# A change to a kernel

A Trainium2 kernel in raw Bass. Each change is traced through the code before it is run; then its result is given, and at the end why.

## The inputs

The reference program's inputs, by name, type and shape:

~~~text
x: float32 [4, 256, 256]
ctx_2048: float32 [4, 256, 256]
L0_attn_Wq: float32 [256, 2048]
L0_attn_Wk: float32 [256, 512]
L0_attn_Wv: float32 [256, 512]
L0_attn_Wo: float32 [2048, 256]
L0_attn_gq: float32 [128]
L0_attn_gk: float32 [128]
L0_xattn_Wq: float32 [256, 256]
L0_xattn_bq: float32 [256]
L0_xattn_Wkv: float32 [256, 512]
L0_xattn_bkv: float32 [512]
L0_xattn_Wp: float32 [256, 256]
L0_xattn_bp: float32 [256]
L0_ffn_w1: float32 [682, 256]
L0_ffn_w3: float32 [682, 256]
L0_ffn_w2: float32 [256, 682]
~~~

## The kernel

This version passes the check below. Parts that the changes do not touch are left out, as marked.

~~~python
from contextlib import ExitStack
import numpy as np
import concourse.bass as bass
from concourse import mybir
F32 = mybir.dt.float32
F32R = mybir.dt.float32r
BF16 = mybir.dt.bfloat16
F16 = mybir.dt.float16
U16 = mybir.dt.uint16
ALU = mybir.AluOpType
ACT = mybir.ActivationFunctionType
AX = mybir.AxisListType
P = 128
def build(nc, ctx, x, ctx_2048, Wq, Wk, Wv, Wo, gq, gk, xWq, xbq, xWkv, xbkv, xWp, xbp, w1, w3, w2, out):
    B, S, D = x.shape
    T = B * S // P
    KT = D // P
    HD = P
    H = Wq.shape[1] // HD
    KV = Wk.shape[1] // HD
    REP = H // KV
    QT = S // P
    PAIRS = H // 2
    UNITS = QT * PAIRS
    NU = B * UNITS
    PREPS = B * PAIRS
    BIG = -1.0e30
    def sb(name, shape, dt):
        return ctx.enter_context(nc.sbuf_tensor(name, shape, dt))
    def pb(name, shape, dt):
        return ctx.enter_context(nc.psum_tensor(name, shape, dt))
    def sem(name):
        return ctx.enter_context(nc.semaphore(name))
    x_sb = sb("x_sb", [P, T, D], F32)
# ... lines 35 to 50 stand in the diff
    ST = PARTS * XD
    FH = w1.shape[0]
    FT = -(-FH // P)
# ... lines 54 to 60 left out
    w1_sb = sb("w1_sb", [P, FT, D], F32)
    w3_sb = sb("w3_sb", [P, FT, D], F32)
    w2_sb = sb("w2_sb", [P, KT, FT * P], F32)
    kv_sb = sb("kv_sb", [P, T, 2 * D], F32)
    vint = sb("vint", [P, T, D], BF16)
    w1T = sb("w1T", [P, KT, FT * P], BF16)
    w3T = sb("w3T", [P, KT, FT * P], BF16)
    with ExitStack() as selfmem:
        def sbs(name, shape, dt):
            return selfmem.enter_context(nc.sbuf_tensor(name, shape, dt))
        wo_sb = sbs("wo_sb", [P, H, D], F32)
        xnT_hi = sbs("xnT_hi", [P, KT, T * P], F32R)
# ... lines 73 to 88 stand in the diff
        v_sb = sbs("v_sb", [P, 2, QT, KV * HD], F32)
        pr = sbs("pr", [P, 4, 2, S], F32)
        negmax = sbs("negmax", [P, 4, 2], F32)
        ebias = sbs("ebias", [P, 4, 2], F32)
        esum = sbs("esum", [P, 4, 2], F32)
        rsum = sbs("rsum", [P, 4, 2], F32)
        pT = sbs("pT", [P, 2, 4 * P], F32)
        oT = sbs("oT", [P, H, S], F32)
    c_T = sb("c_T", [P, 2, KT, P], F32)
    kamax = sb("kamax", [P, 2, XH], F32)
    ksc = sb("ksc", [P, 2, XH], F32)
    krs = sb("krs", [P, 2, XH], F32)
    kd = sb("kd", [P, 2, D], F32)
    kint = sb("kint", [P, 2, D], F32)
    kf = sb("kf", [P, 2, D], F32)
    kr1 = sb("kr1", [P, 2, D], F32)
    kr2 = sb("kr2", [P, 2, D], F32)
    kst = sb("kst", [P, 2, XH, ST], BF16)
    kT6 = sb("kT6", [2 * ST, XH // 2, T * P], BF16)
    vab = sb("vab", [P, D], F32)
    vmx = sb("vmx", [P, D], F32)
    vsc = sb("vsc", [P, D], F32)
    vrs = sb("vrs", [P, D], F32)
    st2 = sb("st2", [P, 2, 6], F32)
# ... lines 113 to 118 left out
    qam = sb("qam", [P, XH], F32)
# ... lines 120 to 128 left out
    xsum = sb("xsum", [P, 2, XH], F32)
    xrs = sb("xrs", [P, XH], F32)
    zo = sb("zo", [P, D], F32)
    zv = sb("zv", [P, D], F32)
    zT = sb("zT", [P, KT, P], F32)
    wabs = sb("wabs", [P, 3], F32)
    wsc = sb("wsc", [P, 3], F32)
    whalf = sb("whalf", [P, 2, 3], F32)
    fac = sb("fac", [P, 1], F32)
    onesq = sb("onesq", [P, P], F32)
    wneg = sb("wneg", [P, FT * D], BF16)
    t1 = sb("t1", [P, FT, D], BF16)
    t3 = sb("t3", [P, FT, D], BF16)
    t2 = sb("t2", [P, KT, FT * P], BF16)
    w2T = sb("w2T", [P, FT, D], BF16)
    CH = 4
    st3 = sb("st3", [P, T, 6], F32)
# ... lines 146 to 154 left out
    ghi = sb("ghi", [P, FT, CH * P], F16)
    glo = sb("glo", [P, FT, CH * P], F16)
    big = [pb(f"big{i}", [P, 2, 512], F32) for i in range(2)]
# ... lines 158 to 192 stand in the diff
    s_bias = sem("s_bias")
    s_exp = sem("s_exp")
    s_rsum = sem("s_rsum")
# ... lines 196 to 200 left out
    s_x1 = sem("s_x1")
    s_out = sem("s_out")
    lx = {n: sem("lx_" + n) for n in ("ctx", "wkv", "xwq", "wp", "b", "w1", "w3", "w2")}
    (s_cT, s_kv, s_kq, s_kf, s_kp, s_kst, s_kstp, s_kT6, s_vab, s_vmx, s_vint, s_dstep, s_pstep, s_veps2, s_rstd2,
     s_x2n, s_x2T, s_qb, s_qst, s_qT6, s_xs, s_xmax, s_xbias, s_xexp, s_xtr, s_evD, s_evA, s_xpv, s_zo, s_zv, s_zT,
     s_y2, s_x2, s_misc, s_wpad, s_wtot, s_wbc, s_wtern, s_wtps, s_wT, s_veps3, s_rstd3, s_x3n, s_fT, s_x3hi, s_x3,
     s_h, s_sig, s_gs, s_gg, s_ghi, s_g, s_fy, s_yo) = (sem(n) for n in (
        "s_cT s_kv s_kq s_kf s_kp s_kst s_kstp s_kT6 s_vab s_vmx s_vint s_dstep s_pstep s_veps2 s_rstd2 "
# ... lines 209 to 230 stand in the diff
    cpro = [("cT", 0)]
    for t in range(T):
# ... lines 233 to 254 stand in the diff
        if n % 8 in ON_ACT:
            eng.wait_ge(s_evA, a)
        else:
            eng.wait_ge(s_evD, n + 1 - a)
    ps_x = [big[0], big[1]]
    ps_y = [bank[0], bank[1]]
    ps_z = bank[2]
    ps_m = bank[3]
# ... lines 263 to 282 left out
    HB = FT * P
    LN255 = float(np.log(255.0))
    GS = 16.0
    ROUND = 12582912.0
    block = ctx.enter_context(nc.Block())
    xr = x.rearrange("b (q p) d -> p (b q) d", p=P)
# ... lines 289 to 310 stand in the diff
            n = v.shape[0]
            sp.dma_start(d[:, :], v.rearrange("(a n) -> a n", a=1).to_broadcast([P, n])).then_inc(lx["b"], 16)
        sp.dma_start(xwq_sb[:, :, :], xWq.rearrange("(k p) n -> p k n", p=P)).then_inc(lx["xwq"], 16)
        sp.dma_start(wp_sb[:, :, :], xWp.rearrange("(k p) n -> p k n", p=P)).then_inc(lx["wp"], 16)
        sp.wait_ge(s_wpad, 3)
        full = FH // P
        for n, d, v in (("w1", w1_sb, w1), ("w3", w3_sb, w3)):
            sp.dma_start(d[:, 0:full, :], v[0:full * P, :].rearrange("(j p) d -> p j d", p=P)).then_inc(lx[n], 16)
            sp.dma_start(d[0:FH - full * P, full, :], v[full * P:FH, :]).then_inc(lx[n], 16)
        sp.dma_start(w2_sb[:, :, 0:FH], w2.rearrange("(k p) h -> p k h", p=P)).then_inc(lx["w2"], 16)
        for t in range(T):
            sp.wait_ge(s_yo, t + 1)
            sp.dma_start(outr[:, t, :], x_sb[:, t, :]).then_inc(s_out, 16)
        sp.wait_ge(s_out, 16 * T)
    @block.gpsimd
    def _(pool):
# ... lines 327 to 411 stand in the diff
        pool.wait_ge(s_x1, T)
        pool.memset(onesq[:, :], 1.0).then_inc(s_wpad, 1)
        pool.memset(qst[:, :, :, :], 0.0).then_inc(s_qpad, 1)
# ... lines 415 to 419 left out
        def heads(ap):
            return ap.rearrange("p (h d) -> p h d", h=XH)
        def k_parts(t):
# ... lines 423 to 432 left out
            pool.tensor_tensor(kst[:, i, :, 2 * XD:3 * XD], r1, kst[:, i, :, XD:2 * XD], ALU.subtract).then_inc(s_kp, 1)
# ... lines 434 to 437 left out
        def ln2_pow(t):
            pool.wait_ge(s_veps2, t + 1)
            pool.tensor_tensor(rstd2[:, t % 2, :], veps2[:, t % 2, :], mhalf[:, 0:1], ALU.pow).then_inc(s_rstd2, 1)
        def x_bias(n):
# ... lines 442 to 445 left out
            pool.tensor_scalar(xbias[:, n % 4, :], xmax[:, n % 4, :], qsc[:, t % 2, h:h + 1], LN255,
                               ALU.mult, ALU.add).then_inc(s_xbias, 1)
        def z_scale(t):
# ... lines 449 to 451 left out
            pool.tensor_tensor(zv[:, :], zo[:, :], vsc[:, :], ALU.mult).then_inc(s_zv, 1)
        def add_bp(t):
            pool.wait_ge(s_y2, t + 1)
            pool.tensor_tensor(x_sb[:, t, :], x_sb[:, t, :], bp_sb[:, :], ALU.add).then_inc(s_x2, 1)
# ... lines 456 to 468 left out
        pool.tensor_tensor(rstd3[:, :], veps3[:, :], mhalf[:, 0:T], ALU.pow).then_inc(s_rstd3, 1)
        for m in range(T // CH * FT):
            pool.wait_ge(s_ghi, m + 1)
            if m >= FT:
                pool.wait_ge(s_fy, (m // FT) * CH)
            pool.tensor_tensor(glo[:, m % FT, :], gg[:, m % 2, :], ghi[:, m % FT, :], ALU.subtract).then_inc(s_g, 1)
    @block.scalar
    def _(act):
        def x_hi(p):
# ... lines 478 to 489 stand in the diff
            if b >= 2:
                act.wait_ge(s_pv, UNITS * (b - 1))
            act.activation(v_sb[:, b % 2, i, :], ring_of(("V", t))[:, :], ACT.Copy).then_inc(s_v, 1)
        def q_copy(n):
            b, j = divmod(n, PAIRS)
            wait_full(act, ("Q", n))
            if b >= 2:
                act.wait_ge(s_scores, UNITS * (b - 1))
            act.activation(qT[:, b % 2, 2 * j:2 * j + 2, :],
                                ring_of(("Q", n))[:, :].rearrange("p (h n) -> p h n", h=2), ACT.Copy).then_inc(s_q, 1)
        def exps(s):
            b, qt, pair, K = unit(s)
# ... lines 502 to 504 left out
            for i in range(2):
                h = 2 * pair + i
                ins = act.activation(pr[:, s % 4, i, 0:K], ps_s[s % 3][:, i * K:(i + 1) * K], ACT.Exp,
                                     bias=ebias[:, s % 4, i:i + 1], scale=rq[:, b % 2, qt, h:h + 1],
# ... lines 509 to 517 stand in the diff
                exps(s - 1)
            for it in slots[s]:
                item(it)
        exps(NU - 1)
        act.wait_ge(s_x1, T)
        def kT6_copy(t):
            act.wait_ge(s_kstp, t + 1)
            act.activation(kT6[:, :, t * P:(t + 1) * P],
                           big[t % 2][0:2 * ST, 0, :].bitcast(BF16).rearrange("p (h n) -> p h n", h=XH // 2),
                           ACT.Copy).then_inc(s_kT6, 1)
        for t in range(T + 2):
            if t < T:
                wait_full(act, ("cT", t))
                if t >= 2:
                    wait_full(act, ("kv", t - 2))
                act.activation(c_T[:, t % 2, :, :], ring_of(("cT", t))[:, 0:D].rearrange("p (k n) -> p k n", k=KT),
                               ACT.Copy).then_inc(s_cT, 1)
            if t >= 2:
                kT6_copy(t - 2)
        def x2T_copy(t):
# ... lines 538 to 540 left out
            act.activation(x2T[:, :, :], ps_m[:, 0:D].rearrange("p (k n) -> p k n", k=KT), ACT.Copy).then_inc(s_x2T, 1)
        def qT6_copy(t, half):
            misc_wait(act, (f"qs{half}", t))
            if t >= 2:
                act.wait_ge(s_xs, XH * (t - 1))
            act.activation(qT6[:, t % 2, half * 8:half * 8 + 8, :],
                           ps_m[0:2 * ST, :].bitcast(BF16).rearrange("p (h n) -> p h n", h=8), ACT.Copy).then_inc(s_qT6, 1)
        def zT_copy(t):
# ... lines 549 to 551 left out
            act.activation(zT[:, :, :], ps_m[:, 0:D].rearrange("p (k n) -> p k n", k=KT), ACT.Copy).then_inc(s_zT, 1)
        def x_exp(n):
# ... lines 554 to 559 left out
            act.activation(lev[:, n % 3, :], ps_x[n % 2][:, :, :].rearrange("p a b -> p (a b)"), ACT.Exp,
                           bias=xbias[:, n % 4, :], scale=qsc[:, t % 2, h:h + 1],
                           accum_out=xsum[:, t % 2, h:h + 1]).then_inc(s_xexp, 1)
        def levT_copy_act(n):
# ... lines 564 to 566 left out
            act.activation(levT[:, n % 4, :], ps_y[n % 2][:, :].bitcast(U16), ACT.Copy).then_inc(s_evA, 1)
# ... lines 568 to 584 left out
        for c in range(T // CH):
            for p in range(c * CH // 2, (c + 1) * CH // 2):
                act.wait_ge(s_fT, p + 1)
                act.activation(x3hi[:, :, 2 * p * P:(2 * p + 2) * P], bank[p % 2][:, :].rearrange("p (k n) -> p k n", k=KT),
                               ACT.Copy).then_inc(s_x3hi, 1)
            for j in range(FT):
                m = c * FT + j
# ... lines 592 to 595 left out
                act.activation(sig[:, m % 2, :], big[m % 2][:, 0, :], ACT.Sigmoid, scale=wsc[:, 0:1]).then_inc(s_sig, 1)
                act.wait_ge(s_gg, m + 1)
                if m >= FT:
                    act.wait_ge(s_fy, c * CH)
# ... lines 600 to 623 stand in the diff
                              ALU.subtract, ALU.mult).then_inc(s_xn, 1)
        def x_lo(p):
            it = ("xT", p)
            dve.wait_ge(s_xhi, p + 1)
# ... lines 628 to 642 stand in the diff
            wait_full(dve, it)
            dve.wait_ge(s_gqk, 1)
            if b >= 2:
# ... lines 646 to 657 stand in the diff
            dve.tensor_tensor(x_sb[:, t, :], ring_of(it)[:, 0:D], x_sb[:, t, :], ALU.add).then_inc(s_x1, 1)
        def maxes(s):
            b, qt, pair, K = unit(s)
            dve.wait_ge(s_scores, s + 1)
            if s >= 4:
                dve.wait_ge(s_bias, s - 3)
            dve.tensor_reduce(negmax[:, s % 4, :], ps_s[s % 3][:, 0:2 * K].rearrange("p (h k) -> p h k", h=2),
                              AX.X, ALU.max, negate=True).then_inc(s_max, 1)
# ... lines 666 to 672 stand in the diff
                              ALU.mult).then_inc(s_bias, 1)
        def recips(s):
            dve.wait_ge(s_exp, s + 1)
# ... lines 676 to 678 left out
        def pT_copy(s):
            b, qt, pair, K = unit(s)
# ... lines 681 to 683 left out
            dve.tensor_copy(pT[:, s % 2, 0:2 * K], ps_t[:, 0:2 * K]).then_inc(s_pT, 1)
        def oT_copy(s):
            b, qt, pair, K = unit(s)
            dve.wait_ge(s_pv, s + 1)
            if b:
                dve.wait_ge(s_full, turn["Y", (b - 1) * QT + qt] + 1)
# ... lines 690 to 712 stand in the diff
                pT_copy(s - 2)
            if s < NU:
# ... lines 715 to 730 stand in the diff
            ins.then_inc(s_dstep, 1)
            return n_d[0]
        def after(n):
            dve.wait_ge(s_dstep, n)
        def heads(ap):
            return ap.rearrange("p (h d) -> p h d", h=XH)
        def scales(am, sc, rs, unit_):
            after(dstep(dve.tensor_scalar(sc, am, unit_, 1e-8, ALU.mult, ALU.max)))
            after(dstep(dve.reciprocal(rs, sc)))
        def kv_bias(t):
            wait_full(dve, ("kv", t))
            if t == 0:
                dve.wait_ge(lx["b"], 48)
            dve.tensor_tensor(kv_sb[:, t, :], ring_of(("kv", t))[:, :], bkv_sb[:, :], ALU.add).then_inc(s_kv, 1)
        def k_quant(t):
            i = t % 2
            dve.wait_ge(s_kv, t + 1)
# ... lines 748 to 753 left out
            dve.tensor_scalar(kint[:, i, :], kd[:, i, :], ROUND, ROUND, ALU.add, ALU.subtract).then_inc(s_kf, 1)
# ... lines 755 to 758 left out
        dve.tensor_reduce(vab[:, :], v_all.rearrange("p t d -> p d t"), AX.X, ALU.max, apply_absolute_value=True).then_inc(s_vab, 1)
# ... lines 760 to 762 left out
        dve.tensor_scalar(vint[:, :, :], v_all, ROUND, ROUND, ALU.add, ALU.subtract).then_inc(s_vint, 1)
# ... lines 764 to 766 left out
        def ln2_b(t):
            after(mark["st"])
            after(dstep(dve.bn_aggr(mv2[:, t % 2, :], st2[:, t % 2, :])))
            dve.tensor_scalar(veps2[:, t % 2, :], mv2[:, t % 2, 1:2], 1e-5, None, ALU.add).then_inc(s_veps2, 1)
        def ln2_c(t):
# ... lines 772 to 774 left out
            dve.tensor_scalar(x2n[:, :], x_sb[:, t, :], mv2[:, t % 2, 0:1], rstd2[:, t % 2, :],
                              ALU.subtract, ALU.mult).then_inc(s_x2n, 1)
        def q_bias(t):
            misc_wait(dve, ("q", t))
            dve.tensor_tensor(qb[:, :], ps_m[:, 0:D], bq_sb[:, :], ALU.add).then_inc(s_qb, 1)
# ... lines 780 to 782 left out
        def q_scales(t):
            after(mark["am"])
            if t >= 2:
                dve.wait_ge(s_xexp, XH * (t - 1))
# ... lines 787 to 790 left out
        def q_round(t):
# ... lines 792 to 796 left out
            for e in range(2):
                src = qd[:, :].rearrange("p (h e d) -> p h e d", e=2, d=XD)[:, :, e:e + 1, :].to_broadcast([P, XH // 2, PARTS, XD])
                dst = qst[:, :, e, e * ST:(e + 1) * ST].rearrange("p h (c d) -> p h c d", c=PARTS)
# ... lines 800 to 812 left out
        def z_out(t):
            dve.wait_ge(s_xexp, XH * (t + 1))
            after(dstep(dve.reciprocal(xrs[:, :], xsum[:, t % 2, :])))
            dve.wait_ge(s_xpv, XH * (t + 1))
            if t:
                dve.wait_ge(s_zv, t)
            dve.tensor_tensor(heads(zo[:, :]), heads(ps_z[:, 0:D]), xrs[:, :].unsqueeze(2).to_broadcast([P, XH, XD]),
                              ALU.mult).then_inc(s_zo, 1)
        def add_y2(t):
            misc_wait(dve, ("y2", t))
            dve.tensor_tensor(x_sb[:, t, :], ps_m[:, 0:D], x_sb[:, t, :], ALU.add).then_inc(s_y2, 1)
# ... lines 824 to 848 left out
        dve.wait_ge(lx["w1"], 32)
        dve.wait_ge(lx["w3"], 32)
        dve.wait_ge(lx["w2"], 16)
        for i, w in enumerate((w1_sb, w3_sb, w2_sb)):
            ins = dve.tensor_reduce(wabs[:, i:i + 1], w[:, :, :], AX.XY, ALU.add, apply_absolute_value=True).then_inc(s_wtot, 1)
        dve.wait_ge(s_wtps, 1)
        dve.tensor_scalar(wsc[:, :], bank[2][:, 0:3], 1.0 / (FH * D), None, ALU.mult).then_inc(s_wbc, 1)
# ... lines 856 to 860 left out
        for i, (w, q) in enumerate(((w1_sb, t1), (w3_sb, t3), (w2_sb, t2))):
            wf, qf = w[:, :, :].rearrange("p a b -> p (a b)"), q[:, :, :].rearrange("p a b -> p (a b)")
            after(dstep(dve.tensor_scalar(wneg[:, :], wf, whalf[:, 1, i:i + 1], None, ALU.is_lt)))
            dve.scalar_tensor_tensor(qf, wf, whalf[:, 0, i:i + 1], wneg[:, :], ALU.is_gt, ALU.subtract).then_inc(s_wtern, 1)
            dve.wait_ge(s_wtern, i + 1)
        for i in range(6):
            dve.wait_ge(s_wtps, 2 + i)
            src = bank[i % 2][:, :].bitcast(BF16)
            if i < 4:
                d = (w1T, w3T)[i // 2][:, i % 2, :]
                src = src[:, 0:HB]
            else:
                h0, h1 = ((0, 4), (4, FT))[i - 4]
                d = w2T[:, h0:h1, :]
                src = src[:, 0:(h1 - h0) * D].rearrange("p (a b) -> p a b", b=D)
            dve.tensor_copy(d, src).then_inc(s_wT, 1)
# ... lines 877 to 883 left out
        dve.tensor_scalar(veps3[:, :], mv3[:, :, 1], 1e-5, None, ALU.add).then_inc(s_veps3, 1)
        dve.wait_ge(s_rstd3, 1)
        for p in range(T // 2):
            for i in range(2):
# ... lines 888 to 890 left out
                dve.tensor_scalar(x3n[i][:, :], x_sb[:, t, :], mv3[:, t, 0:1], rstd3[:, t:t + 1],
                                  ALU.subtract, ALU.mult).then_inc(s_x3n, 1)
            dve.wait_ge(s_x3hi, p + 1)
            sl = slice(2 * p * P, (2 * p + 2) * P)
            dve.tensor_tensor(x3lo[:, :, sl], bank[p % 2][:, :].rearrange("p (k n) -> p k n", k=KT), x3hi[:, :, sl],
                              ALU.subtract).then_inc(s_x3, 1)
            if p == CH // 2 - 1 or p == T // 2 - 1:
                for j in range(FT):
# ... lines 899 to 902 left out
                    dve.scalar_tensor_tensor(gs[:, m % 2, :], big[m % 2][:, 0, :], 1.0 / GS, sig[:, m % 2, :],
                                             ALU.mult, ALU.mult).then_inc(s_gs, 1)
# ... lines 905 to 907 left out
                    dve.tensor_tensor(gg[:, m % 2, :], big[m % 2][:, 1, :], gs[:, m % 2, :], ALU.mult).then_inc(s_gg, 1)
                for t in range(2 * p + 2 - CH, 2 * p + 2):
                    dve.wait_ge(s_fy, t + 1)
                    dve.scalar_tensor_tensor(x_sb[:, t, :], bank[2 + t % 2][:, 0:D], fac[:, 0:1], x_sb[:, t, :],
# ... lines 912 to 918 stand in the diff
                for wp, xp in ((w_hi, xnT_hi), (w_hi, xnT_lo), (w_lo, xnT_hi)):
                    a, c = (wp, xp) if w_is_lhs else (xp, wp)
                    ins = pe.matmul(out_ap, a[:, k, lhs_cols], c[:, k, rhs_cols], start=(n == 0), stop=(n == 3 * KT - 1))
                    n += 1
            return ins
        def x_transpose(p):
            it = ("xT", p)
            wait_free(pe, it)
            pe.wait_ge(s_xn, 2 * p + 2)
            r = ring_of(it)
            for i in range(2):
                for k in range(KT):
                    o = k * 2 * P + i * P
                    ins = pe.transpose(r[:, o:o + P], xn[i][:, k * P:(k + 1) * P], identF[:, :])
            ins.then_inc(s_full, 1)
        def kv(it):
# ... lines 935 to 941 stand in the diff
            it = ("kT", t)
            wait_free(pe, it)
            pe.wait_ge(s_kn, t + 1)
            for h in range(KV):
                ins = pe.transpose(ring_of(it)[:, h * P:(h + 1) * P], kn[:, t % 2, h * HD:(h + 1) * HD], identF[:, :])
            ins.then_inc(s_full, 1)
        def q(n):
            it = ("Q", n)
# ... lines 950 to 971 stand in the diff
            b, qt = divmod(t, QT)
            pe.wait_ge(ld["wo"], 16)
            pe.wait_ge(s_oT, b * UNITS + (qt + 1) * PAIRS)
            for h in range(H):
                ins = pe.matmul(ring_of(it)[:, 0:D], oT[:, h, qt * P:(qt + 1) * P], wo_sb[:, h, :], start=(h == 0), stop=(h == H - 1))
            ins.then_inc(s_full, 1)
        def scores(s):
# ... lines 979 to 987 stand in the diff
                pe.matmul(o, qT[:, b % 2, h, qt * P:(qt + 1) * P], kT[:, b % 2, h // REP, 0:K], start=True, stop=True)
                ins = pe.matmul(ps_s[s % 3][:, i * K + qt * P:(i + 1) * K], identB[:, :], mask[:, :], start=False, stop=True,
                                skip_group_check=True)
            ins.then_inc(s_scores, 1)
        def transposes(s):
            b, qt, pair, K = unit(s)
# ... lines 994 to 1001 left out
        def pv(s):
            b, qt, pair, K = unit(s)
# ... lines 1004 to 1006 left out
            pe.wait_ge(s_v, QT * b + qt + 1)
            kvh = 2 * pair // REP
            for kb in range(qt + 1):
# ... lines 1010 to 1016 stand in the diff
            elif it[0] in "KV":
                kv(it)
            elif it[0] == "kT":
# ... lines 1020 to 1034 stand in the diff
            if 2 <= s < NU + 2:
                transposes(s - 2)
            for it in slots[s]:
# ... lines 1038 to 1045 stand in the diff
        def turn_k(t):
            pe.wait_ge(s_kp, t + 1)
            if t >= 2:
                pe.wait_ge(s_kT6, t - 1)
            dst = big[t % 2][0:2 * ST, 0, :].bitcast(BF16)
            for h in range(XH // 2):
                ins = pe.transpose(dst[:, h * P:(h + 1) * P], kst[:, t % 2, 2 * h:2 * h + 2, :].rearrange("p h d -> p (h d)"), identB[:, :])
            ins.then_inc(s_kstp, 1)
        for it in cpro:
# ... lines 1055 to 1059 left out
            else:
                pe.wait_ge(s_cT, t + 1)
                for k in range(KT):
                    ins = pe.matmul(ring_of(it)[:, :], c_T[:, t % 2, k, :], wkv_sb[:, k, :], start=(k == 0), stop=(k == KT - 1))
            ins.then_inc(s_full, 1)
# ... lines 1065 to 1068 left out
        def x_misc(it):
# ... lines 1070 to 1080 left out
            elif k_ in ("qs0", "qs1"):
                pe.wait_ge(s_qst, t + 1)
                h0 = 8 * int(k_[2])
                dst = ps_m[0:2 * ST, :].bitcast(BF16)
# ... lines 1085 to 1107 left out
        def x_turn(n):
# ... lines 1109 to 1111 left out
            dst = ps_y[n % 2][:, :].bitcast(BF16)
# ... lines 1113 to 1126 left out
        for it in misc[:4]:
# ... lines 1128 to 1146 left out
        for i in range(6):
            dst = bank[i % 2][:, :].bitcast(BF16)
            if i >= 2:
                pe.wait_ge(s_wT, i - 1)
            if i < 4:
                pe.wait_ge(s_wtern, i // 2 + 1)
                src = (t1, t3)[i // 2]
# ... lines 1154 to 1199 left out
def kernel(**inputs):
# ... lines 1201 to 1204 left out
    for name in _INS:
        a = np.ascontiguousarray(inputs[name])
        arrays[f"in_{name}"] = a
        args.append(nc.dram_tensor(f"in_{name}", a.shape, mybir.dt.from_np(a.dtype), kind="ExternalInput").ap())
# ... lines 1209 to 1213 left out
~~~

## The check

Each version is built for the chip and then run in the instruction-level simulator with its race detector on. The run must end, and the outputs must be finite and agree with the reference within bounds. A version can fail by a data race, a semaphore race, a deadlock, NaN or inf, wrong values, a read of memory that it has not written, or a refusal by the build. The simulator fills memory that was never written with NaN and refuses most reads of bytes that still belong to an earlier tile.

## Change 1, to the kernel above

~~~diff
--- before.py
+++ after.py
@@ -35,16 +35,15 @@
     identF = sb("identF", [P, P], F32)
     identB = sb("identB", [P, P], BF16)
     mask = sb("mask", [P, P], BF16)
-    ones = sb("ones", [P, 1], F32)
     mhalf = sb("mhalf", [P, QT * H], F32)
     gqk = sb("gqk", [P, 3], F32)
     NW = (H + 2 * KV) * HD
     with ExitStack() as early:
         def sb_early(name, shape, dt):
             return early.enter_context(nc.sbuf_tensor(name, shape, dt))
-        stage = [sb_early(f"stage{i}", [P, KT, 1024], F32) for i in range(2)]
         w_hi = sb_early("w_hi", [P, KT, NW], F32R)
         w_lo = sb_early("w_lo", [P, KT, NW], F32R)
+        stage = sb_early("stage", [P, KT, NW], F32)
     XH = 16
     XD = D // XH
     PARTS = 3
@@ -73,16 +72,13 @@
         xnT_lo = sbs("xnT_lo", [P, KT, T * P], F32R)
         st = sbs("st", [P, T, 6], F32)
         mv = sbs("mv", [P, T, 2], F32)
-        veps = sbs("veps", [P, T], F32)
         rstd = sbs("rstd", [P, T], F32)
         xn = [sbs(f"xn{i}", [P, D], F32) for i in range(2)]
         qT = sbs("qT", [P, 2, H, S], F32)
-        q2 = sbs("q2", [P, 2, 2, S], F32)
-        qms = sbs("qms", [P, QT, H], F32)
+        qss = sbs("qss", [P, 2, QT, H], F32)
         rq = sbs("rq", [P, 2, QT, H], F32)
-        kraw = sbs("kraw", [P, 2, KV * HD], F32)
-        k2 = sbs("k2", [P, KV * HD], F32)
-        kms = sbs("kms", [P, 2, KV], F32)
+        k_sq = sbs("k_sq", [P, KV, HD], BF16)
+        kss = sbs("kss", [P, 2, KV], F32)
         rk = sbs("rk", [P, 2, KV], F32)
         kn = sbs("kn", [P, 2, KV * HD], F32)
         kT = sbs("kT", [P, 2, KV, S], F32)
@@ -158,35 +154,30 @@
     bank = [pb(f"bank{i}", [P, 512], F32) for i in range(4)]
     ps_s = [big[0][:, 0, :], big[0][:, 1, :], big[1][:, 0, :]]
     ps_t = big[1][:, 1, :]
-    ring = [bank[0], bank[1]]
+    ring = [bank[0], bank[1], bank[3]]
     ps_o = bank[2]
-    ps_r = bank[3]
-    ld = {n: sem("ld_" + n) for n in ("x0", "x1", "w0", "w1", "w2", "g", "wo")}
+    ld = {n: sem("ld_" + n) for n in ("x0", "x1", "w0", "w1", "w2", "w3", "w4", "w5", "g", "wo")}
     s_qpad = sem("s_qpad")
     s_const = sem("s_const")
     s_whi = sem("s_whi")
     s_wlo = sem("s_wlo")
+    s_wloP = sem("s_wloP")
+    s_eps = sem("s_eps")
+    s_qss = sem("s_qss")
     s_st = sem("s_st")
     s_mv = sem("s_mv")
-    s_veps = sem("s_veps")
     s_rstd = sem("s_rstd")
     s_xn = sem("s_xn")
     s_gqk = sem("s_gqk")
     s_full = sem("s_full")
     s_xhi = sem("s_xhi")
     s_xlo = sem("s_xlo")
-    s_kraw = sem("s_kraw")
     s_v = sem("s_v")
-    s_k2 = sem("s_k2")
     s_kss = sem("s_kss")
-    s_kms = sem("s_kms")
     s_rk = sem("s_rk")
     s_kn = sem("s_kn")
     s_kT = sem("s_kT")
     s_q = sem("s_q")
-    s_q2 = sem("s_q2")
-    s_ssq = sem("s_ssq")
-    s_qms = sem("s_qms")
     s_rq = sem("s_rq")
     s_scores = sem("s_scores")
     s_max = sem("s_max")
@@ -209,22 +200,27 @@
         "s_x2n s_x2T s_qb s_qst s_qT6 s_xs s_xmax s_xbias s_xexp s_xtr s_evD s_evA s_xpv s_zo s_zv s_zT "
         "s_y2 s_x2 s_misc s_wpad s_wtot s_wbc s_wtern s_wtps s_wT s_veps3 s_rstd3 s_x3n s_fT s_x3hi s_x3 "
         "s_h s_sig s_gs s_gg s_ghi s_g s_fy s_yo").split())
-    pro = [("xT", p) for p in range(T // 2)]
+    pro = [("xT", 0)]
     for t in range(QT):
         pro += [("K", t), ("V", t)]
-    pro += [("Q", n) for n in range(PAIRS)]
-    pro.insert(len(pro) - 3, ("kT", 0))
-    pro.insert(len(pro) - 2, ("kT", 1))
+    pro += [("Q", 0), ("kT", 0), ("Q", 1), ("kT", 1)]
+    for n in range(2, PAIRS):
+        pro += [("Q", n), ("R", n - 2)]
+    pro += [("R", PAIRS - 2), ("R", PAIRS - 1)]
     slots = {s: [] for s in range(NU + 6)}
     for b in range(B):
         s0 = b * UNITS
         if b + 1 < B:
+            at = [("xT", b + 1)]
+            k0, q0 = (b + 1) * QT, (b + 1) * PAIRS
+            for i, its in enumerate((
+                    [("xT", b + 1)], [("K", k0)], [("V", k0)], [("K", k0 + 1)], [("V", k0 + 1), ("kT", k0)], [("Q", q0)],
+                    [("kT", k0 + 1), ("Q", q0 + 1)])):
+                slots[s0 + i] += its
             for j in range(PAIRS):
-                slots[s0 + 2 * j].append(("Q", (b + 1) * PAIRS + j))
-            for i in range(QT):
-                slots[s0 + 1 + 4 * i].append(("K", (b + 1) * QT + i))
-                slots[s0 + 3 + 4 * i].append(("V", (b + 1) * QT + i))
-                slots[s0 + 12 + 2 * i].append(("kT", (b + 1) * QT + i))
+                if j >= 2:
+                    slots[s0 + 5 + j].append(("Q", q0 + j))
+                slots[s0 + 7 + j].append(("R", q0 + j))
         slots[s0 + 13].append(("Y", b * QT))
         slots[min(s0 + UNITS + 4, NU + 5)].append(("Y", b * QT + 1))
     order = pro + [it for s in sorted(slots) for it in slots[s]]
@@ -233,22 +229,22 @@
         cpro += [("cT", t + 1)] * (t + 1 < T) + [("kv", t)]
     order += cpro
     turn = {it: n for n, it in enumerate(order)}
-    on_bank = [[it for it in order if turn[it] % 2 == i] for i in range(2)]
+    NR = len(ring)
     def ring_of(it):
-        return ring[turn[it] % 2]
+        return ring[turn[it] % NR]
     def wait_full(eng, it):
         eng.wait_ge(s_full, turn[it] + 1)
-    read_by = {"xT": s_xlo, "K": s_kraw, "V": s_v, "Q": s_q, "kT": s_kT, "Y": s_x1, "cT": s_cT, "kv": s_kv}
+    read_by = {"xT": s_xlo, "K": s_kn, "V": s_v, "Q": s_q, "R": s_qss, "kT": s_kT, "Y": s_x1, "cT": s_cT, "kv": s_kv}
     def wait_free(eng, it):
-        if turn[it] >= 2:
-            kind, n = order[turn[it] - 2]
+        if turn[it] >= NR:
+            kind, n = order[turn[it] - NR]
             eng.wait_ge(read_by[kind], n + 1)
     def unit(s):
         b, u = divmod(s, UNITS)
         qt, pair = divmod(u, PAIRS)
         return b, qt, pair, (qt + 1) * P
     NX = T * XH
-    ON_ACT = (2, 5, 7)
+    ON_ACT = (0, 3, 6)
     act_copies = [n for n in range(NX) if n % 8 in ON_ACT]
     def copied_wait(eng, n):
         a = sum(1 for m in range(n + 1) if m % 8 in ON_ACT)
@@ -289,22 +285,17 @@
     outr = out.rearrange("b (q p) d -> p (b q) d", p=P)
     @block.sync
     def _(sp):
-        half = T // 2
-        sp.dma_start(x_sb[:, 0:half, :], xr[:, 0:half, :]).then_inc(ld["x0"], 16)
-        sp.dma_start(stage[0][:, :, 0:512], Wk.rearrange("(k p) n -> p k n", p=P)).then_inc(ld["w0"], 16)
-        sp.dma_start(stage[0][:, :, 512:1024], Wv.rearrange("(k p) n -> p k n", p=P)).then_inc(ld["w0"], 16)
-        sp.dma_start(x_sb[:, half:T, :], xr[:, half:T, :]).then_inc(ld["x1"], 16)
+        sp.dma_start(x_sb[:, 0:QT, :], xr[:, 0:QT, :]).then_inc(ld["x0"], 16)
         wqr = Wq.rearrange("(k p) n -> p k n", p=P)
-        sp.dma_start(stage[1][:, :, :], wqr[:, :, 0:1024]).then_inc(ld["w1"], 16)
-        sp.dma_start(gqk[:, 0:1], gq.rearrange("(p a) -> p a", a=1)).then_inc(ld["g"], 16)
-        sp.dma_start(gqk[:, 1:2], gk.rearrange("(p a) -> p a", a=1)).then_inc(ld["g"], 16)
+        for g, w in enumerate((Wk.rearrange("(k p) n -> p k n", p=P), Wv.rearrange("(k p) n -> p k n", p=P),
+                               wqr[:, :, 0:512], wqr[:, :, 512:1024], wqr[:, :, 1024:1536], wqr[:, :, 1536:2048])):
+            sp.dma_start(stage[:, :, g * 512:(g + 1) * 512], w).then_inc(ld[f"w{g}"], 16)
+            if g == 1:
+                sp.dma_start(gqk[:, 0:1], gq.rearrange("(p a) -> p a", a=1)).then_inc(ld["g"], 16)
+                sp.dma_start(gqk[:, 1:2], gk.rearrange("(p a) -> p a", a=1)).then_inc(ld["g"], 16)
+        sp.dma_start(x_sb[:, QT:T, :], xr[:, QT:T, :]).then_inc(ld["x1"], 16)
         sp.dma_start(wo_sb[:, :, :], Wo.rearrange("(h p) n -> p h n", p=P)).then_inc(ld["wo"], 16)
-        sp.wait_ge(s_whi, 1)
-        sp.wait_ge(s_wlo, 1)
-        sp.dma_start(stage[0][:, :, :], wqr[:, :, 1024:2048]).then_inc(ld["w2"], 16)
         sp.wait_ge(s_full, turn["Q", PREPS - 1] + 1)
-        sp.wait_ge(s_wlo, 3)
-        sp.wait_ge(s_whi, 3)
         sp.dma_start(ctx_sb[:, :, :], ctx_2048.rearrange("b (q p) d -> p (b q) d", p=P)).then_inc(lx["ctx"], 16)
         sp.dma_start(wkv_sb[:, :, :], xWkv.rearrange("(k p) n -> p k n", p=P)).then_inc(lx["wkv"], 16)
         for d, v in ((bkv_sb, xbkv), (bq_sb, xbq), (bp_sb, xbp)):
@@ -327,85 +318,65 @@
         pool.memset(identF[:, :], 0.0).then_inc(s_const, 1)
         pool.memset(identB[:, :], 0.0).then_inc(s_const, 1)
         pool.memset(mask[:, :], 0.0).then_inc(s_const, 1)
-        pool.memset(ones[:, :], 1.0).then_inc(s_const, 1)
         pool.memset(mhalf[:, :], -0.5).then_inc(s_const, 1)
-        pool.wait_ge(s_const, 5)
+        pool.wait_ge(s_const, 4)
         for m in (identF, identB):
             pool.affine_select(out=m[:, :], in_=m[:, :], compare_op=ALU.not_equal, fill=1.0, base=0,
                                pattern=[[-1, P]], channel_multiplier=1).then_inc(s_const, 1)
         pool.affine_select(out=mask[:, :], in_=mask[:, :], compare_op=ALU.is_ge, fill=BIG, base=0,
                            pattern=[[-1, P]], channel_multiplier=1).then_inc(s_const, 1)
-        pool.wait_ge(s_veps, 1)
-        pool.tensor_tensor(rstd[:, :], veps[:, :], mhalf[:, 0:T], ALU.pow).then_inc(s_rstd, 1)
-        def w_lo_part(c):
-            pool.wait_ge(ld[f"w{c}"], 32 if c == 0 else 16)
-            pool.wait_ge(s_whi, c + 1)
-            sl = slice(c * 1024, c * 1024 + 1024)
-            pool.tensor_tensor(w_lo[:, :, sl], stage[c % 2][:, :, :], w_hi[:, :, sl].bitcast(F32),
-                               ALU.subtract).then_inc(s_wlo, 1)
-        def k_square(t):
-            pool.wait_ge(s_kraw, t + 1)
-            if t:
-                pool.wait_ge(s_kss, t)
-            pool.tensor_tensor(k2[:, :], kraw[:, t % 2, :], kraw[:, t % 2, :], ALU.mult).then_inc(s_k2, 1)
-        def k_norm(b):
-            pool.wait_ge(s_kms, b + 1)
-            pool.tensor_tensor(rk[:, :, :], kms[:, :, :],
-                               mhalf[:, 0:2 * KV].rearrange("p (a b) -> p a b", a=2), ALU.pow).then_inc(s_rk, 1)
-            pool.wait_ge(s_rk, b + 1)
-            if b:
-                pool.wait_ge(s_full, turn["kT", 2 * b - 1] + 1)
-            for i in range(2):
-                pool.tensor_tensor(kn[:, i, :].rearrange("p (h d) -> p h d", h=KV),
-                                   kraw[:, i, :].rearrange("p (h d) -> p h d", h=KV),
-                                   rk[:, i, :].unsqueeze(2).to_broadcast([P, KV, HD]), ALU.mult).then_inc(s_kn, 1)
-        def q_square(n):
+        n_root = [0]
+        def root(dst, src, eps, mh):
+            pool.tensor_scalar(src, src, eps, None, ALU.add).then_inc(s_eps, 1)
+            n_root[0] += 1
+            pool.wait_ge(s_eps, n_root[0])
+            return pool.tensor_tensor(dst, src, mh, ALU.pow)
+        def ln_rstd(t0, t1):
+            pool.wait_ge(s_mv, t1)
+            root(rstd[:, t0:t1], mv[:, t0:t1, 1], 1e-5, mhalf[:, 0:t1 - t0]).then_inc(s_rstd, 1)
+        def w_lo_part(g):
+            pool.wait_ge(s_whi, g + 1)
+            sl = slice(g * 512, (g + 1) * 512)
+            pool.tensor_tensor(w_lo[:, :, sl], stage[:, :, sl], w_hi[:, :, sl].bitcast(F32),
+                               ALU.subtract).then_inc(s_wloP, 1)
+        def k_norm(t):
+            pool.wait_ge(s_kss, t + 1)
+            if t >= 2:
+                pool.wait_ge(s_kn, t - 1)
+            root(rk[:, t % 2, :], kss[:, t % 2, :], 1e-6, mhalf[:, 0:KV]).then_inc(s_rk, 1)
+        def q_norm(n):
             b, j = divmod(n, PAIRS)
-            pool.wait_ge(s_q, n + 1)
-            if n >= 2:
-                pool.wait_ge(s_ssq, n - 1)
-            q = qT[:, b % 2, 2 * j:2 * j + 2, :]
-            pool.tensor_tensor(q2[:, n % 2, :, :], q, q, ALU.mult).then_inc(s_q2, 1)
-        def q_norm(b):
-            pool.wait_ge(s_qms, b + 1)
-            if b >= 2:
+            pool.wait_ge(s_qss, n + 1)
+            if b >= 2 and j == 0:
                 pool.wait_ge(s_bias, UNITS * (b - 1))
                 pool.wait_ge(s_exp, UNITS * (b - 1))
-            pool.tensor_tensor(rq[:, b % 2, :, :], qms[:, :, :],
-                               mhalf[:, :].rearrange("p (a b) -> p a b", a=QT), ALU.pow).then_inc(s_rq, 1)
+            root(rq[:, b % 2, :, 2 * j:2 * j + 2], qss[:, b % 2, :, 2 * j:2 * j + 2], 1e-6,
+                 mhalf[:, 0:2 * QT].rearrange("p (a b) -> p a b", a=QT)).then_inc(s_rq, 1)
         def p_norm(s):
             _, _, _, K = unit(s)
             pool.wait_ge(s_rsum, s + 1)
             p = pr[:, s % 4, :, 0:K]
             pool.tensor_tensor(p, p, rsum[:, s % 4, :].unsqueeze(2).to_broadcast([P, 2, K]),
                                ALU.mult).then_inc(s_pn, 1)
-        w_lo_part(0)
-        k_square(0)
-        k_square(1)
-        w_lo_part(1)
-        k_norm(0)
-        w_lo_part(2)
-        for n in range(PAIRS):
-            q_square(n)
-        q_norm(0)
+        ln_rstd(0, QT)
+        w_lo_part(4)
+        w_lo_part(5)
+        for it in pro:
+            if it[0] == "K":
+                k_norm(it[1])
+            if it == ("K", QT - 1):
+                ln_rstd(QT, T)
+            if it[0] == "R":
+                q_norm(it[1])
         for s in range(NU + 1):
-            b, u = divmod(s, UNITS)
             if s >= 1:
                 p_norm(s - 1)
-            if s == NU:
-                break
             for it in slots[s]:
                 if it[0] == "K":
-                    k_square(it[1])
-                if it[0] == "Q":
-                    q_square(it[1])
-            if b + 1 < B and u == 8:
-                k_norm(b + 1)
-            if b + 1 < B and u == UNITS - 1:
-                q_norm(b + 1)
+                    k_norm(it[1])
+                if it[0] == "R":
+                    q_norm(it[1])
         pool.wait_ge(s_full, turn["Q", PREPS - 1] + 1)
-        pool.wait_ge(s_wlo, 3)
-        pool.wait_ge(s_whi, 3)
         pool.memset(w1_sb[:, FT - 1, :], 0.0).then_inc(s_wpad, 1)
         pool.memset(w3_sb[:, FT - 1, :], 0.0).then_inc(s_wpad, 1)
         pool.memset(w2_sb[:, :, FH:HB], 0.0).then_inc(s_wpad, 1)
@@ -478,12 +449,32 @@
             wait_full(act, ("xT", p))
             act.activation(xnT_hi[:, :, 2 * p * P:(2 * p + 2) * P],
                            ring_of(("xT", p))[:, :].rearrange("p (k n) -> p k n", k=KT), ACT.Copy).then_inc(s_xhi, 1)
-        def k_copy(t):
+        def w_hi_part(g):
+            act.wait_ge(ld[f"w{g}"], 16)
+            sl = slice(g * 512, (g + 1) * 512)
+            act.activation(w_hi[:, :, sl], stage[:, :, sl], ACT.Copy).then_inc(s_whi, 1)
+        def k_squares(t):
             wait_full(act, ("K", t))
+            if t:
+                act.wait_ge(s_kss, t)
             if t >= 2:
-                act.wait_ge(s_kn, t // 2 * 2)
-                act.wait_ge(s_k2, t // 2 * 2)
-            act.activation(kraw[:, t % 2, :], ring_of(("K", t))[:, :], ACT.Copy).then_inc(s_kraw, 1)
+                act.wait_ge(s_rk, t - 1)
+            for h in range(KV):
+                ins = act.activation(k_sq[:, h, :], ring_of(("K", t))[:, h * HD:(h + 1) * HD], ACT.Square,
+                                     scale=HD ** -0.5, accum_out=kss[:, t % 2, h:h + 1])
+            ins.then_inc(s_kss, 1)
+        def q_squares(n):
+            b, j = divmod(n, PAIRS)
+            wait_full(act, ("R", n))
+            if n >= 2 * PAIRS:
+                act.wait_ge(s_rq, n - 2 * PAIRS + 1)
+            for qt in range(QT):
+                for i in range(2):
+                    o = (qt * 2 + i) * P
+                    blk = ring_of(("R", n))[:, o:o + P]
+                    ins = act.activation(blk, blk, ACT.Square, scale=HD ** -0.5,
+                                         accum_out=qss[:, b % 2, qt, 2 * j + i:2 * j + i + 1])
+            ins.then_inc(s_qss, 1)
         def v_copy(t):
             b, i = divmod(t, QT)
             wait_full(act, ("V", t))
@@ -509,9 +500,14 @@
                                      accum_out=esum[:, s % 4, i:i + 1])
             ins.then_inc(s_exp, 1)
         def item(it):
-            {"xT": x_hi, "K": k_copy, "V": v_copy, "Q": q_copy}.get(it[0], lambda n: None)(it[1])
+            {"xT": x_hi, "K": k_squares, "V": v_copy, "Q": q_copy, "R": q_squares}.get(it[0], lambda n: None)(it[1])
         act.preload_act_table(ACT.Exp)
-        for it in pro:
+        w_hi_part(0)
+        w_hi_part(1)
+        item(pro[0])
+        for g in range(2, 6):
+            w_hi_part(g)
+        for it in pro[1:]:
             item(it)
         for s in range(NU):
             if s >= 1:
@@ -600,24 +596,20 @@
                 act.activation(ghi[:, j, :], gg[:, m % 2, :], ACT.Copy).then_inc(s_ghi, 1)
     @block.vector
     def _(dve):
-        for t in range(T):
-            dve.wait_ge(ld["x0" if t < T // 2 else "x1"], 16)
-            dve.bn_stats(st[:, t, :], x_sb[:, t, :]).then_inc(s_st, 1)
-            if t == T // 2 - 1:
-                dve.wait_ge(ld["w0"], 32)
-                dve.tensor_copy(w_hi[:, :, 0:1024], stage[0][:, :, :]).then_inc(s_whi, 1)
-        for t in range(T):
-            dve.wait_ge(s_st, t + 1)
-            dve.bn_aggr(mv[:, t, :], st[:, t, :]).then_inc(s_mv, 1)
-        dve.wait_ge(s_mv, T)
-        dve.tensor_scalar(veps[:, :], mv[:, :, 1], 1e-5, None, ALU.add).then_inc(s_veps, 1)
-        dve.wait_ge(ld["w1"], 16)
-        dve.tensor_copy(w_hi[:, :, 1024:2048], stage[1][:, :, :]).then_inc(s_whi, 1)
-        dve.wait_ge(ld["g"], 32)
-        dve.scalar_tensor_tensor(gqk[:, 2:3], gqk[:, 0:1], float(HD) ** -0.5, gqk[:, 1:2],
-                                 ALU.mult, ALU.mult).then_inc(s_gqk, 1)
-        dve.wait_ge(s_rstd, 1)
+        def x_stats(t0, t1):
+            dve.wait_ge(ld["x0" if t0 == 0 else "x1"], 16)
+            for t in range(t0, t1):
+                dve.bn_stats(st[:, t, :], x_sb[:, t, :]).then_inc(s_st, 1)
+            for t in range(t0, t1):
+                dve.wait_ge(s_st, t + 1)
+                dve.bn_aggr(mv[:, t, :], st[:, t, :]).then_inc(s_mv, 1)
+        def w_lo_part(g):
+            dve.wait_ge(s_whi, g + 1)
+            sl = slice(g * 512, (g + 1) * 512)
+            dve.tensor_tensor(w_lo[:, :, sl], stage[:, :, sl], w_hi[:, :, sl].bitcast(F32),
+                              ALU.subtract).then_inc(s_wlo, 1)
         def x_norm(t):
+            dve.wait_ge(s_rstd, 1 if t < QT else 2)
             if t >= 2:
                 dve.wait_ge(s_full, turn["xT", t // 2 - 1] + 1)
             dve.tensor_scalar(xn[t % 2][:, :], x_sb[:, t, :], mv[:, t, 0:1], rstd[:, t:t + 1],
@@ -628,15 +620,14 @@
             sl = slice(2 * p * P, (2 * p + 2) * P)
             dve.tensor_tensor(xnT_lo[:, :, sl], ring_of(it)[:, :].rearrange("p (k n) -> p k n", k=KT),
                                    xnT_hi[:, :, sl].bitcast(F32), ALU.subtract).then_inc(s_xlo, 1)
-        def k_ms(t):
-            dve.wait_ge(s_k2, t + 1)
+        def k_normed(t):
+            wait_full(dve, ("K", t))
+            dve.wait_ge(s_rk, t + 1)
             if t >= 2:
-                dve.wait_ge(s_rk, t // 2)
-            dve.tensor_reduce(kms[:, t % 2, :], k2[:, :].rearrange("p (h d) -> p h d", h=KV), AX.X,
-                              ALU.add).then_inc(s_kss, 1)
-            if t % 2:
-                dve.wait_ge(s_kss, t + 1)
-                dve.tensor_scalar(kms[:, :, :], kms[:, :, :], 1.0 / HD, 1e-6, ALU.mult, ALU.add).then_inc(s_kms, 1)
+                wait_full(dve, ("kT", t - 2))
+            dve.tensor_tensor(kn[:, t % 2, :].rearrange("p (h d) -> p h d", h=KV),
+                              ring_of(("K", t))[:, :].rearrange("p (h d) -> p h d", h=KV),
+                              rk[:, t % 2, :].unsqueeze(2).to_broadcast([P, KV, HD]), ALU.mult).then_inc(s_kn, 1)
         def kT_copy(t):
             it = ("kT", t)
             b, i = divmod(t, QT)
@@ -646,12 +637,6 @@
                 dve.wait_ge(s_scores, UNITS * (b - 1))
             dve.tensor_scalar(kT[:, b % 2, :, i * P:(i + 1) * P], ring_of(it)[:, :].rearrange("p (h n) -> p h n", h=KV),
                                    gqk[:, 2:3], None, ALU.mult).then_inc(s_kT, 1)
-        def q_ms(b):
-            dve.wait_ge(s_ssq, PAIRS * (b + 1))
-            if b:
-                dve.wait_ge(s_rq, b)
-            dve.tensor_scalar(qms[:, :, :], ps_r[:, 0:QT * H].rearrange("p (a b) -> p a b", a=QT), 1.0 / HD, 1e-6,
-                              ALU.mult, ALU.add).then_inc(s_qms, 1)
         def add_x1(t):
             it = ("Y", t)
             wait_full(dve, it)
@@ -666,7 +651,7 @@
         def biases(s):
             b, qt, pair, K = unit(s)
             dve.wait_ge(s_max, s + 1)
-            dve.wait_ge(s_rq, b + 1)
+            dve.wait_ge(s_rq, b * PAIRS + pair + 1)
             if s >= 4:
                 dve.wait_ge(s_exp, s - 3)
             dve.tensor_tensor(ebias[:, s % 4, :], negmax[:, s % 4, :], rq[:, b % 2, qt, 2 * pair:2 * pair + 2],
@@ -690,23 +675,34 @@
             dve.tensor_copy(oT[:, 2 * pair:2 * pair + 2, qt * P:(qt + 1) * P],
                             ps_o[:, 0:2 * P].rearrange("p (h n) -> p h n", h=2)).then_inc(s_oT, 1)
         def item(it):
+            if it[0] == "xT":
+                x_lo(it[1])
             if it[0] == "K":
-                k_ms(it[1])
+                k_normed(it[1])
             if it[0] == "kT":
                 kT_copy(it[1])
             if it[0] == "Y":
                 add_x1(it[1])
-        for p in range(T // 2):
-            x_norm(2 * p)
-            x_norm(2 * p + 1)
-            x_lo(p)
-            if p == 1:
-                dve.wait_ge(ld["w2"], 16)
-                dve.tensor_copy(w_hi[:, :, 2048:3072], stage[0][:, :, :]).then_inc(s_whi, 1)
-        for it in pro:
+        x_stats(0, QT)
+        for t in range(QT):
+            x_norm(t)
+        w_lo_part(0)
+        w_lo_part(1)
+        item(pro[0])
+        w_lo_part(2)
+        w_lo_part(3)
+        dve.wait_ge(ld["g"], 32)
+        dve.scalar_tensor_tensor(gqk[:, 2:3], gqk[:, 0:1], float(HD) ** -0.5, gqk[:, 1:2],
+                                 ALU.mult, ALU.mult).then_inc(s_gqk, 1)
+        for it in pro[1:4]:
             item(it)
-        q_ms(0)
+        x_stats(QT, T)
+        for it in pro[4:]:
+            item(it)
+        for t in range(QT):
+            x_norm(QT + t)
         for s in range(NU + 6):
+            b = s // UNITS
             if s < NU:
                 maxes(s)
             if 2 <= s < NU + 2:
@@ -715,16 +711,16 @@
                 biases(s)
             if 1 <= s < NU + 1:
                 recips(s - 1)
+            for it in slots.get(s - 1, []):
+                if it[0] == "K":
+                    item(it)
             if 3 <= s < NU + 3:
                 oT_copy(s - 3)
             for it in slots[s]:
                 if it[0] != "K":
                     item(it)
-            for it in slots.get(s - 2, []):
-                if it[0] == "K":
-                    item(it)
-            if s % UNITS == UNITS - 1 and s + 1 < NU:
-                q_ms(s // UNITS + 1)
+            if s % UNITS >= UNITS - 2 and b + 2 < B:
+                x_norm((b + 2) * QT + s % UNITS - (UNITS - 2))
         n_d = [0]
         def dstep(ins):
             n_d[0] += 1
@@ -912,7 +908,7 @@
                                              ALU.mult, ALU.add).then_inc(s_yo, 1)
     @block.tensor
     def _(pe):
-        pe.wait_ge(s_const, 8)
+        pe.wait_ge(s_const, 7)
         def split_products(out_ap, lhs_cols, rhs_cols, w_is_lhs):
             n = 0
             for k in range(KT):
@@ -935,7 +931,7 @@
             wait_free(pe, it)
             t = it[1]
             pe.wait_ge(s_xlo, t // 2 + 1)
-            pe.wait_ge(s_wlo, 1)
+            pe.wait_ge(s_wlo, 1 if it[0] == "K" else 2)
             c = 0 if it[0] == "K" else KV * HD
             split_products(ring_of(it)[:, :], slice(t * P, t * P + P), slice(c, c + KV * HD), False).then_inc(s_full, 1)
         def kT_(t):
@@ -950,22 +946,26 @@
             wait_free(pe, it)
             b, j = divmod(n, PAIRS)
             if b == 0:
-                pe.wait_ge(s_wlo, 2 if j < PAIRS // 2 else 3)
+                g = 2 + 2 * j // 4
+                if g < 4:
+                    pe.wait_ge(s_wlo, g + 1)
+                else:
+                    pe.wait_ge(s_wloP, g - 3)
             pe.wait_ge(s_xlo, b + 1)
             for i in range(2):
                 c = 2 * KV * HD + (2 * j + i) * HD
                 ins = split_products(ring_of(it)[:, i * S:(i + 1) * S], slice(c, c + HD), slice(b * S, (b + 1) * S), True)
             ins.then_inc(s_full, 1)
-        def ssq(n):
+        def q_turned(n):
+            it = ("R", n)
+            wait_free(pe, it)
             b, j = divmod(n, PAIRS)
-            pe.wait_ge(s_q2, n + 1)
-            if b and j == 0:
-                pe.wait_ge(s_qms, b)
-            for i in range(2):
-                for qt in range(QT):
-                    c = qt * H + 2 * j + i
-                    ins = pe.matmul(ps_r[:, c:c + 1], q2[:, n % 2, i, qt * P:(qt + 1) * P], ones[:, :], start=True, stop=True)
-            ins.then_inc(s_ssq, 1)
+            pe.wait_ge(s_q, n + 1)
+            for qt in range(QT):
+                for i in range(2):
+                    o = (qt * 2 + i) * P
+                    ins = pe.transpose(ring_of(it)[:, o:o + P], qT[:, b % 2, 2 * j + i, qt * P:(qt + 1) * P], identF[:, :])
+            ins.then_inc(s_full, 1)
         def y(t):
             it = ("Y", t)
             wait_free(pe, it)
@@ -979,9 +979,8 @@
             b, qt, pair, K = unit(s)
             if s >= 3:
                 pe.wait_ge(s_exp, s - 2)
-            if s % UNITS == 0:
-                pe.wait_ge(s_q, PAIRS * (b + 1))
-                pe.wait_ge(s_kT, QT * (b + 1))
+            pe.wait_ge(s_q, PAIRS * b + pair + 1)
+            pe.wait_ge(s_kT, QT * b + qt + 1)
             for i in range(2):
                 h = 2 * pair + i
                 o = ps_s[s % 3][:, i * K:(i + 1) * K]
@@ -1010,7 +1009,6 @@
                 ins = pe.matmul(ps_o[:, 0:2 * P], v_sb[:, b % 2, kb, kvh * HD:(kvh + 1) * HD],
                                 pT[:, s % 2, kb * 2 * P:(kb + 1) * 2 * P], start=(kb == 0), stop=(kb == qt))
             ins.then_inc(s_pv, 1)
-        late = []
         def item(it):
             if it[0] == "xT":
                 x_transpose(it[1])
@@ -1020,15 +1018,12 @@
                 kT_(it[1])
             elif it[0] == "Y":
                 y(it[1])
+            elif it[0] == "R":
+                q_turned(it[1])
             else:
                 q(it[1])
-            if late:
-                ssq(late.pop())
-            if it[0] == "Q":
-                late.append(it[1])
         for it in pro:
             item(it)
-        ssq(late.pop())
         for s in range(NU + 6):
             if s < NU:
                 scores(s)
@@ -1038,8 +1033,6 @@
                 item(it)
             if 3 <= s < NU + 3:
                 pv(s - 3)
-            if s % UNITS == UNITS - 1 and late:
-                ssq(late.pop())
         pe.wait_ge(s_x1, T)
         pe.wait_ge(lx["ctx"], 16)
         pe.wait_ge(lx["wkv"], 16)
~~~

### Trace

1. Hunks in diff order.
 - `ones` goes; `stage` becomes one `[P, KT, NW]` buffer placed after `w_hi` and `w_lo`.
 - Self-attention buffers: `veps,q2,qms,kraw,k2,kms` go; `qss,k_sq,kss` come.
 - PSUM: `ring` gains `bank[3]`, `ps_r` goes. Semaphores `w3..w5`, `s_wloP`, `s_eps`, `s_qss` are added.
 - `pro`, `slots`, `read_by`, `wait_free`: new "R" items, per-batch "xT", distance `NR` = 3. `ON_ACT` changes.
 - SP: six weight loads into `stage`, `wo` with no wait; later `s_wlo`/`s_whi` waits go.
 - Pool: `root`, `k_norm`, `q_norm`, `w_lo_part(4,5)`. ACT: `w_hi_part`, `k_squares`, `q_squares`. DVE: `w_lo_part(0..3)`, `k_normed`, staggered `x_norm`. PE: `q_turned`, finer waits.

2. Sizes. `ring_of(("xT", p))` is 512 wide and viewed as `(k n)` with n = 256, so KT = 2 and D = 256. `Q` writes `i * S:(i + 1) * S` into 512, so S = 256, QT = 2. Six 512-column groups make NW = 3072, hence H = 16, KV = 4, PAIRS = 8, UNITS = 16. The `x_exp` read of `ps_x` takes 1024 values per query against `kT6` of `T * P` keys, so T = 8, B = 4, NU = 64. The test `p == CH // 2 - 1 or p == T // 2 - 1` covers both chunks only for T = 8, which agrees.

3. `stage` footprint. Before: two buffers of 2·1024·4 = 8192 bytes, 16384 in all; `w_hi` and `w_lo` are 2·3072·4 = 24576 each. The early set was 65536 bytes. Now `stage` is 24576 and the early set is 73728, with `stage` at offsets 49152 to 73728. The question is what occupies offsets 65536 to 73728 while `stage` is live.

4. Once `early` closes, its bytes are free for later allocations. The names allocated before `selfmem` opens, with sizes:
 - Seven omitted lines, matching seven names used later: `ctx_sb` 8·256·4 = 8192, `wkv_sb` 2·512·4 = 4096, `xwq_sb` 2048, `wp_sb` 2048, `bkv_sb` 2048, `bq_sb` 1024, `bp_sb` 1024. These sum to 20480, taking fp32, which fits their plain DMA loads.
 - `kv_sb` 8·512·4 = 16384; `vint` 8·256·2 = 4096.
 - `w1_sb`, `w3_sb`, `w2_sb` are 1024·FT each, `w1T`, `w3T` 512·FT each: 4096·FT.
 Total 40960 + 4096·FT.

5. FT. `((0, 4), (4, FT))` and `src[:, 0:HB]` in a 1024-element bf16 bank give FT from 5 to 8. A hidden width of about 8/3·256 = 683, with the partial last tile the code pads, gives FT = 6. Then the sum is 40960 + 24576 = 65536, precisely the old early size. For FT = 7 it is 69632, still below 73728; only FT = 8 reaches it. FH is `w1.shape[0]`, 682 in the input list. The exact match at FT = 6 suggests that these buffers were placed before `selfmem` to cover the early region.

6. With stack allocation, `wo_sb`, the first `selfmem` buffer, starts at offset 65536 and is 16·256·4 = 16384 bytes. It then covers `stage` offsets 65536 to 73728. `stage` k = 1 starts at 49152 + 12288 = 61440, so the overlap starts 4096 bytes into that row: columns 1024 to 3071 of k = 1, groups g = 2 to 5. Who orders these accesses?
 - Writers: `sp.dma_start(stage[:, :, g * 512:(g + 1) * 512], w)` and, soon after, `sp.dma_start(wo_sb[:, :, :], ...)`. Nothing stands between except other DMA starts, no wait.
 - Readers: ACT `w_hi_part(2..5)`, DVE `w_lo_part(2,3)`, Pool `w_lo_part(4,5)`, which wait on `ld`/`s_whi` only.
 The Trainium skill's DMA page states that two DMAs through one engine are not ordered and that only a completion semaphore orders them. The `wo` write is therefore unordered both with the `stage` writes and with their reads. In the old layout the sum covered the whole early region, so `wo_sb` lay clear of it.

7. Removed SP waits: `s_wlo` 3 and `s_whi` 3 before the `ctx` load. The remaining `sp.wait_ge(s_full, turn["Q", PREPS - 1] + 1)` follows every projection. PE waited on `s_wlo` to 4 and `s_wloP` to 2 for batch 0, and those increments follow the `stage` reads and `w_hi` writes. Covered.

8. Prologue progress. Pool runs `ln_rstd(0, 2)` after `s_mv` 2, then groups 4 and 5 after `s_whi` 5 and 6; ACT emits all six before `pro[1:]`, needing only loads and `xT` 0. DVE supplies `xn` first. `k_norm(0)` needs `s_kss` 1; DVE `K` waits `s_rk` 1; then `x_stats(QT, T)` feeds the second `ln_rstd`, which Pool reaches after `k_norm(1)`. No cycle.

9. Ring of three, batch 1 at slots 0 to 5: xT, K2, V2, K3, V3, kT2, Q8. V3 waits for K2's reader, `k_normed`, at DVE slot 2; Q8 waits for K3's reader at DVE slot 4, with PE at slot 5. Pool's `k_norm(3)` follows `p_norm(2)` in slot 3. These only look backwards. A last batch, b = 3, has the same offsets; `x_norm` for it is issued at slots 30 and 31, before PE slot 32.

10. `q_squares` squares in place in PSUM: ACT may read and write fp32 there. The bank's next writer waits `s_qss` n + 1. `qss` is reused after `s_rq` n − 15, and `rq` after `s_bias`/`s_exp` of UNITS·(b − 1). `k_sq` is written by ACT only, again after `s_kss` t; `kss` is reused after `s_rk` t − 1. Each closes.

11. `root` adds in place, waits on `s_eps` counted by Pool alone, then takes the power. `s_wlo` counts DVE only and `s_wloP` Pool only, so no wait can be met by mixed increments.

12. `bank[3]` also serves `ps_m` later. The wait in `x_misc` is left out; that handover stays undecided on the printed lines.

13. Weighing: the schedule and semaphores trace cleanly. The early region grew by 8192 bytes while the buffers meant to cover it did not, so the unguarded `wo` load lands on `stage` groups 2 to 5 during the opening loads. That depends on FT below 8 and on stack placement, both likely. The forecast is a data race between the `wo_sb` DMA and the `stage` accesses.

Verdict before the run: it fails with a data race (chance of passing: 24 in 100).

### Result

The version failed with a data race.

~~~text
RaceCondition: Single-core race (core 0)
WRITE(wo_sb) without proper synchronization with prior op WRITE(stage) that updates ld_w2 to 16, but this WRITE only waited on ld_w2 >= 0. Both are SDMA packets (numbered per (queue, engine) ring, over the whole run, in the order their producers registered them): prior is packets on HWDGE queue of SP (qSPDynamicHW) engines 0,1,2,3,4,5,6,7,8,9,10,11,12,13,14,15 (#5 on engine 0); current is packets on HWDGE queue of SP (qSPDynamicHW) engines 0,1,2,3,4,5,6,7,8,9,10,11,12,13,14,15 (#10 on engine 0): same ring (engine 0), but no packet from #5 up to (not including) #10 carries DMB or WB, and a bit  [cut]
Prior Instruction I-57 :  SP DMACopy out=[dt.float32@stage_set+1024:[[6144, 128], [3072, 2], [1, 512]]] in=[dt.float32@in_L0_attn_Wq_set:[[2048, 128], [262144, 2], [1, 512]]] queue=qSPDynamicHW mode=Copy oob_is_err=True cce_op=AluOpType.bypass single_packet=False ant_dge_precooked=True  update:S[ld_w2]+=16
Current Instruction I-62 :  SP DMACopy out=[dt.float32@wo_sb_set:[[4096, 128], [256, 16], [1, 256]]] in=[dt.float32@in_L0_attn_Wo_set:[[256, 128], [32768, 16], [1, 256]]] queue=qSPDynamicHW mode=Copy oob_is_err=True cce_op=AluOpType.bypass single_packet=False ant_dge_precooked=True  update:S[ld_wo]+=16
~~~

## Trying a fix

Step 6 found it: I-62 writes `wo_sb` over bytes that I-57, the group 2 load into `stage` (`ld_w2`), writes earlier. A repair can hold that load until every `stage` group is written and read; waits on both `w_lo` counters do this and keep the layout.

~~~diff
--- before.py
+++ after.py
@@ -295,4 +295,6 @@
                 sp.dma_start(gqk[:, 1:2], gk.rearrange("(p a) -> p a", a=1)).then_inc(ld["g"], 16)
         sp.dma_start(x_sb[:, QT:T, :], xr[:, QT:T, :]).then_inc(ld["x1"], 16)
+        sp.wait_ge(s_wlo, 4)
+        sp.wait_ge(s_wloP, 2)
         sp.dma_start(wo_sb[:, :, :], Wo.rearrange("(h p) n -> p h n", p=P)).then_inc(ld["wo"], 16)
         sp.wait_ge(s_full, turn["Q", PREPS - 1] + 1)
~~~

Count 4 of `s_wlo` closes groups 0 to 3, count 2 of `s_wloP` groups 4 and 5. Each subtraction follows its `s_whi`, hence ACT's read and that group's load. No cycle arises: the `x0`, `x1`, weight and `g` loads are issued before the waits, and `wo` is first needed by `y`. No space changes. The main risk is a fault hidden until now, such as the later handover of `bank[3]` to `ps_m` on left-out lines. Chance of passing: 77 in 100.

The patched version passed the check.

The run confirms that the two waits close the race, and no other fault showed; the patched version was not run on a chip. The patch cures the fault: both counters are needed, since the overlap likely spans groups 2 to 5, read last by DVE and Pool. It gives up the overlap of the `wo_sb` load with the weight split. No run tested either wait alone, so neither is proven necessary by a run.

## Why change 1 failed

The rule that decides is in the Trainium skill's DMA page: a later DMA's write is not ordered after an earlier DMA's write, even on one queue. Before the change, the `wo_sb` load was also issued with no wait behind the first `stage` loads, and that version passed, which fits the sums by which `wo_sb` lay clear of the smaller early region. A chip could be harmed too: `w_hi_part(2)` waits only for `ld[f"w{g}"]`, so Wo's bytes can replace Wq's before they are read, or a late Wq write can corrupt `wo_sb`.

The trace in hindsight. The forecast was right. Step 6 decided it, on the layout sums of steps 3 to 5. Step 4 rested on left-out lines, the seven guessed buffers, and step 5 on a guessed FH, which the input list gives as 682. The result supports the total they give together, since a start at 65536 makes group 2 the first one hit, whereas FT = 7 would start `wo_sb` at 69632, column 2048, group 4. Step 12's doubt over `bank[3]` concerns lines the patched version keeps, so its run raised no objection there; that settles nothing about a chip. The trace named no second fault, and the run of the patched version showed none.

To carry over. When a change enlarges a buffer in a scope whose bytes are reused later, add up what is allocated between its close and the first buffer loaded early, and check that this still covers the larger footprint, or that the load waits until every earlier write and read of the shared bytes has completed.
